# A change to a kernel

A Trainium2 kernel in raw Bass. Each change is traced through the code before it is run; then its result is given, and at the end why.

## The inputs

From the reference program:

~~~python
kernel_name = 'mk_conv_seq_d4_conv_nchw256_r4_36d872'
~~~

The reference program's inputs, by name, type and shape:

~~~text
x: float32 [4, 64, 16, 16]
L0_conv_Wq: float32 [32, 64]
L0_conv_bq: float32 [32]
L0_conv_Wk: float32 [32, 64]
L0_conv_bk: float32 [32]
L0_conv_Wv: float32 [64, 64]
L0_conv_bv: float32 [64]
L1_conv_Wf: float32 [8, 64]
L1_conv_bf: float32 [8]
L1_conv_Wg: float32 [8, 64]
L1_conv_bg: float32 [8]
L1_conv_Wh: float32 [64, 64]
L1_conv_bh: float32 [64]
L1_conv_gamma: float32 [1]
L2_conv_Wq: float32 [64, 64]
L2_conv_Wk: float32 [64, 64]
L2_conv_Wv: float32 [64, 64]
L2_conv_gamma: float32 [1]
L3_conv_gn_w: float32 [64]
L3_conv_gn_b: float32 [64]
L3_conv_qkv_w: float32 [192, 64]
L3_conv_qkv_b: float32 [192]
L3_conv_proj_w: float32 [64, 64]
L3_conv_proj_b: float32 [64]
L3_conv_gproj_w: float32 [64, 64]
L3_conv_gproj_b: float32 [64]
~~~

## The kernel

This version passes the check below. Parts that the changes do not touch are left out, as marked.

~~~python
from contextlib import ExitStack
import numpy as np
import concourse.bass as bass
from concourse import mybir
B, C, N = 4, 64, 256
PAIRS = 2
P = 128
HALF = N // 2
HID0 = 32
HID1 = 8
HEADS, HD = 8, 8
GROUP = 2
# ... lines 13 to 15 left out
K_LOW = (1, 3)
QUAD = 32
MAXROW = KINDS3 * HD
HPG = P // QUAD
EPS = 1e-5
# ... lines 21 to 27 stand in the diff
        "gn_w", "gn_b", "proj_b", "gproj_b"]
def places():
    at, where, spans = 0, {}, []
    for group in GROUPS:
        first = at
# ... lines 33 to 51 left out
def conv_attention_chain(nc: bass.Bass, x: bass.AP, pack: bass.AP, out: bass.AP):
    f32, f32r = mybir.dt.float32, mybir.dt.float32r
    ALU, ACT, AX = mybir.AluOpType, mybir.ActivationFunctionType, mybir.AxisListType
# ... lines 55 to 57 left out
    A_ORDER, BC_ORDER = layer3_bank_items()
    A_ITEM = {item: n for n, item in enumerate(A_ORDER)}
    BC_ITEM = {item: n for n, item in enumerate(BC_ORDER)}
    R = range(PAIRS)
    with ExitStack() as ctx:
        def sb(name, shape, dt=f32):
            return ctx.enter_context(nc.sbuf_tensor(name, shape, dt))
        def pair_sb(name, shape, dt=f32):
            return [sb(f"{name}{p}", shape, dt) for p in R]
        def pair_sem(name):
            return [ctx.enter_context(nc.semaphore(f"{name}{p}")) for p in R]
        W = sb("W", [P, width])
        def w(name):
            a, n = where[name]
            return W[:, a:a + n]
        def col(name):
            a = where["cols"][0] + COLS.index(name)
            return W[:, a:a + 1]
# ... lines 76 to 81 stand in the diff
        V = pair_sb("V", [P, 2, P])
        VS = pair_sb("VS", [P, 2, P])
        M1 = pair_sb("M1", [P, N], f32r)
        F1 = pair_sb("F1", [C, N], f32r)
        G1 = pair_sb("G1", [C, N], f32r)
        NM = [[sb(f"NM{p}{b}", [P, 2]) for b in range(2)] for p in R]
        SUM = [[sb(f"SUM{p}{b}", [P, 2]) for b in range(2)] for p in R]
        RS = [[sb(f"RS{p}{b}", [P, 2]) for b in range(2)] for p in R]
        E = [[sb(f"E{p}{b}", [P, 2, N]) for b in range(2)] for p in R]
        ET = [[sb(f"ET{p}{b}", [P, 2, N]) for b in range(2)] for p in R]
        ST6 = pair_sb("ST6", [P, 6])
        MV = pair_sb("MV", [P, 2])
        GM = pair_sb("GM", [P, 8])
        half_pow = sb("half_pow", [P, 1])
        XN = pair_sb("XN", [P, N])
# ... lines 97 to 99 left out
        QKS = [[sb(f"QKS{p}{i}", [P, 2, N], f32r) for i in range(3)] for p in R]
        KM = [[sb(f"KM{p}{i}", [P, HPG, N], f32r) for i in range(3)] for p in R]
# ... lines 102 to 109 left out
        OT = pair_sb("OT", [P, N])
        Y = pair_sb("Y", [P, N])
        PS = [ctx.enter_context(nc.psum_tensor(f"PS{p}", [P, 2048], f32)) for p in R]
        bank_a = [PS[p][:, 0:512] for p in R]
        bank_b = [PS[p][:, 512:1024] for p in R]
        bank_c = [PS[p][:, 1024:1536] for p in R]
        bank_d = [PS[p][:, 1536:2048] for p in R]
        bank_bc = [PS[p][:, 512:1536] for p in R]
        x_loaded = pair_sem("x_loaded")
        w_loaded = [ctx.enter_context(nc.semaphore(f"w_loaded{g}")) for g in range(len(GROUPS))]
        prep_vector = ctx.enter_context(nc.semaphore("prep_vector"))
# ... lines 121 to 126 stand in the diff
        exps = pair_sem("exps")
        recips = pair_sem("recips")
        divided = pair_sem("divided")
        turned = pair_sem("turned")
        turned_out = pair_sem("turned_out")
        turned_out1 = pair_sem("turned_out1")
        mixed = pair_sem("mixed")
        x_new = pair_sem("x_new")
        stat = pair_sem("stat")
        group_mean, rstd, xn_out, gfeat_made = (pair_sem(n) for n in
                                                ("group_mean", "rstd", "xn_out", "gfeat_made"))
        q_high, q_low, k_high, k_low = (pair_sem(n) for n in ("q_high", "q_low", "k_high", "k_low"))
        a_full, bc_full = pair_sem("a_full"), pair_sem("bc_full")
        maxima3, max_high = pair_sem("maxima3"), pair_sem("max_high")
        max_parts, aug_out = pair_sem("max_parts"), pair_sem("aug_out")
        stack_out, km_out = pair_sem("stack_out"), pair_sem("km_out")
        exps3, mixed3 = pair_sem("exps3"), pair_sem("mixed3")
        o_out, recips3, on_out, ot_out = (pair_sem(n) for n in ("o_out", "recips3", "on_out", "ot_out"))
# ... lines 145 to 161 left out
        def _(pool):
            for p in R:
                pool.memset(Ks[p][:, :, :], 0.0).then_inc(prep_pool, 1)
            for p in R:
                pool.memset(AUGW[p][:, :, :].bitcast(f32), 0.0).then_inc(prep_pool, 1)
                for b in range(2):
                    pool.memset(VA[p][b][:, :, :, :], 0.0).then_inc(prep_pool, 1)
            for k in sel:
                pool.memset(sel[k][:, :, :].bitcast(f32), 0.0).then_inc(prep_pool, 1)
            pool.memset(half_pow[:, :], -0.5).then_inc(prep_pool, 1)
            pool.wait_ge(prep_pool, ZEROED)
            for p in R:
                for b in range(2):
                    pool.memset(VA[p][b][:, :, :, HD:HD + 1], 1.0).then_inc(prep_pool, 1)
            pool.wait_ge(w_loaded[1], 16)
            pool.wait_ge(w_loaded[2], 16)
            pool.tensor_copy(ident_r[:, :], ident).then_inc(prep_pool, 1)
            fold = w("fold").rearrange("p (h d) -> p h d", d=HD)
            for side, low in (("q", Q_LOW), ("k", K_LOW)):
                for kind in range(KINDS3):
# ... lines 182 to 201 stand in the diff
                return t[rows, half * HALF:(half + 1) * HALF]
            def values(p, lhs, weights):
                for half in range(2):
                    mm = pe.matmul(bank_c[p][:, half * P:(half + 1) * P],
                                   lhs[:, half * HALF:(half + 1) * HALF], weights,
                                   start=True, stop=True)
                mm.then_inc(v_made[p], 1)
            def project(layer, p):
                if layer == 0:
                    pe.wait_ge(x_loaded[p], 16)
                    if p == 0:
                        pe.wait_ge(w_loaded[0], 16)
                else:
                    if p == 0:
                        pe.wait_ge(w_loaded[layer], 16)
                    pe.wait_ge(x_new[p], layer)
# ... lines 218 to 254 stand in the diff
                    pe.wait_ge(divided[p], 4)
                else:
                    pe.wait_ge(turned_out[p], layer // 2 + 1)
                    pe.wait_ge(turned_out1[p], layer // 2 + 1)
                lhs, rhs = (VS[p], E[p]) if layer == 1 else (V[p], ET[p])
                for m in range(2):
                    for b in range(2):
                        mm = pe.matmul(bank_c[p][b * C:(b + 1) * C, 0:N],
# ... lines 263 to 295 stand in the diff
                    return
                name, *at = A_ORDER[A_ITEM[item] - 1]
                if name == "score":
                    pe.wait_ge(maxima3[p], HPG * at[0] + at[1] + 1)
                elif name == "aug":
                    pe.wait_ge(aug_out[p], at[0] + 1)
                elif name == "turn":
                    pe.wait_ge(on_out[p], at[0] + 1)
                else:
                    pe.wait_ge(ot_out[p], 1)
# ... lines 306 to 316 left out
            def stacks(s, p):
# ... lines 318 to 320 left out
                if s == 0:
                    pe.wait_ge(prep_pool, PREPARED)
# ... lines 323 to 325 left out
                for i, (side, hi, lo) in enumerate((("q", QH, QL), ("k", KH, KL))):
                    for part, t in (("h", hi), ("l", lo)):
                        lhs = sel[side + part][rows, g * HPG:(g + 1) * HPG, :]
                        mm = pe.matmul(bank_b[p][:, i * N:(i + 1) * N],
                                       lhs.rearrange("c h r -> c (h r)"), t[p][rows, :],
                                       start=(part == "h"), stop=(part == "l"))
# ... lines 332 to 338 stand in the diff
                                   KM[p][s % 3][:, j, :], start=True, stop=True)
                mm.then_inc(a_full[p], 1)
            def max_rows(s, p):
                a_turn(p, ("aug", s))
                pe.wait_ge(max_parts[p], s + 1)
                for half in range(2):
                    mm = pe.matmul(bank_a[p][:, half * HALF:(half + 1) * HALF],
                                   AUGW[p][:, half, :], ident_r[:, :], start=True, stop=True)
                mm.then_inc(a_full[p], 1)
            def score_t(s, two, p):
# ... lines 349 to 370 left out
            def turn3(b, p):
                a_turn(p, ("turn", b))
                pe.wait_ge(o_out[p], b + 1)
                for half in range(2):
                    for g in range(2):
                        i = 2 * half + g
                        tp = pe.transpose(bank_a[p][:, i * P:(i + 1) * P],
                                          OS[p][:, g, half * HALF:(half + 1) * HALF], ident)
                tp.then_inc(a_full[p], 1)
            def back3(p):
                a_turn(p, ("back",))
                pe.wait_ge(on_out[p], 2)
                for half in range(2):
                    tp = pe.transpose(bank_a[p][:, half * HALF:(half + 1) * HALF],
                                      ON[p][:, half, :, :].rearrange("q b c -> q (b c)"), ident)
                tp.then_inc(a_full[p], 1)
            def out3(p):
                a_turn(p, ("out",))
# ... lines 389 to 478 stand in the diff
                act.wait_ge(bc_full[p], BC_ITEM[("stacks", s)] + 1)
                if s >= 3:
                    act.wait_ge(bc_full[p], BC_ITEM[("score_t", s - 3, 1)] + 1)
                act.activation(QKS[p][s % 3][:, 1, :], bank_b[p][:, N:2 * N], ACT.Identity,
                               bias=col("ones_rows")).then_inc(stack_out[p], 1)
                act.activation(QKS[p][s % 3][:, 0, :], bank_b[p][:, 0:N], ACT.Copy)\
                    .then_inc(stack_out[p], 1)
            def exps_t(s, two, p):
                act.wait_ge(bc_full[p], BC_ITEM[("score_t", s, two)] + 1)
                if s >= 2:
                    act.wait_ge(mixed3[p], s - 1)
                act.activation(E3[p][s % 2][two][:, :, :, :].rearrange("k j m q -> k (j m q)"),
                               bank_bc[p][:, :], ACT.Exp, scale=float(HD) ** -0.5)\
                    .then_inc(exps3[p], 1)
            def o_copy(b, p):
# ... lines 494 to 570 stand in the diff
                    .then_inc(turned_out1[p], 1)
            def residual(layer, p):
                dve.wait_ge(mixed[p], layer + 1)
                if layer == 0:
                    dve.tensor_tensor(X[p][:, :], bank_c[p][:, 0:N], X[p][:, :], ALU.add)\
                        .then_inc(x_new[p], 1)
# ... lines 577 to 596 stand in the diff
            def statistics(p):
# ... lines 598 to 631 stand in the diff
                    .then_inc(k_low[p], 1)
            def values3(p):
                dve.wait_ge(v_made[p], 4)
                if p == 0:
                    dve.wait_ge(prep_pool, PREPARED)
                for b in range(2):
                    src = bank_c[p][:, 0:N].rearrange("t (h b e d) -> t h b e d", h=2, b=2, d=HD)
                    bias = w("vb3")[:, 0:C].rearrange("t (e d) -> t e d", d=HD)
                    v = dve.tensor_tensor(VA[p][b][:, :, :, 0:HD], src[:, :, b],
                                          bias.unsqueeze(1).broadcast_to([P, 2, HEADS, HD]), ALU.add)
                v.then_inc(v_out[p], 1)
            def maxima_of(s, j, p):
                dve.wait_ge(a_full[p], A_ITEM[("score", s, j)] + 1)
                dve.tensor_reduce(NM3[p][:, :, j], bank_a[p].rearrange("q (h k) -> q h k", h=2),
                                  AX.X, ALU.max, negate=True).then_inc(maxima3[p], 1)
            def parts_of_maxima(s, p):
                dve.wait_ge(maxima3[p], 4 * s + 4)
                to = AUGW[p][:, :, :].rearrange("q h (j r) -> q h j r", r=QUAD)
                dve.tensor_copy(to[:, :, :, MAXROW], NM3[p][:, :, :]).then_inc(max_high[p], 1)
                dve.wait_ge(max_high[p], s + 1)
                dve.tensor_tensor(to[:, :, :, MAXROW + 1], NM3[p][:, :, :],
                                  to[:, :, :, MAXROW].bitcast(f32), ALU.subtract)\
                    .then_inc(max_parts[p], 1)
            def add_max_rows(s, p):
                dve.wait_ge(a_full[p], A_ITEM[("aug", s)] + 1)
                if s > 0:
                    dve.wait_ge(bc_full[p], BC_ITEM[("score_t", s - 1, 1)] + 1)
                dve.tensor_tensor(QSA[p][:, :], QKS[p][s % 3][:, 0, :].bitcast(f32),
                                  bank_a[p][:, 0:N], ALU.add)\
                    .then_inc(aug_out[p], 1)
            def divide3(b, p):
                item = A_ITEM[("turn", b)]
                dve.wait_ge(a_full[p], item + 1)
                src = bank_a[p].rearrange("q (i j r) -> q i j r", i=4, r=QUAD)
                dve.reciprocal(R3[p][:, :, :], src[:, :, :, HD]).then_inc(recips3[p], 1)
                dve.wait_ge(recips3[p], b + 1)
                for half in range(2):
                    d = dve.tensor_tensor(
                        ON[p][:, half, b, :].rearrange("q (i j d) -> q i j d", i=2, d=HD),
                        src[:, 2 * half:2 * half + 2, :, 0:HD],
# ... lines 672 to 707 stand in the diff
    def put(name, t):
        a, n = where[name]
        pack[:t.shape[0], a:a + t.shape[1]] = t
    def both(name, wt):
# ... lines 712 to 714 left out
    def column(name, v):
# ... lines 716 to 738 left out
    column("bk0", np.tile(np.concatenate([i["L0_conv_bk"], pad]), 2))
# ... lines 740 to 743 left out
    column("bq3", np.tile(qkv_b[0:C], 2))
    column("bk3", np.tile(qkv_b[C:2 * C], 2))
    for name, v in (("gn_w", i["L3_conv_gn_w"]), ("gn_b", i["L3_conv_gn_b"]),
                    ("proj_b", i["L3_conv_proj_b"]), ("gproj_b", i["L3_conv_gproj_b"])):
        column(name, np.tile(v, 2))
    rows = np.arange(P)
    column("low1", np.concatenate([np.isin(rows[:C] // HID1 % KINDS1, Q_LOW),
                                   np.isin(rows[:C] // HID1 % KINDS1, K_LOW)]))
    column("ones_rows", (rows % QUAD == MAXROW) | (rows % QUAD == MAXROW + 1))
# ... lines 753 to 758 stand in the diff
    import concourse.bacc as bacc
    from concourse.bass_utils import run_bass_kernel_spmd
    inputs = {k: np.asarray(v) for k, v in inputs.items()}
    arrays = {"x": np.ascontiguousarray(inputs["x"]), "pack": packed(inputs)}
# ... lines 763 to 768 left out
~~~

## The check

Each version is built for the chip and then run in the instruction-level simulator with its race detector on. The run must end, and the outputs must be finite and agree with the reference within bounds. A version can fail by a data race, a semaphore race, a deadlock, NaN or inf, wrong values, a read of memory that it has not written, or a refusal by the build. The simulator fills memory that was never written with NaN and refuses most reads of bytes that still belong to an earlier tile.

## Change 1, to the kernel above

~~~diff
--- before.py
+++ after.py
@@ -21,7 +21,7 @@
 GROUPS = [
     [("wq0", P), ("wk0", P), ("wv0", P), ("vb0", P), ("cols", 16)],
     [("ident", P), ("w1", P), ("wv1", P), ("vb1", P)],
-    [("wq2", P), ("wk2", P), ("wv2", P), ("fold", C), ("gavg", P), ("heads", HPG)],
+    [("wq2", P), ("wk2", P), ("wv2", P), ("fold", C), ("gavg", P), ("heads", HPG), ("eps", 2)],
     [("wq3", P), ("wk3", P), ("wv3", P), ("vb3", P), ("wg3", P), ("wp3", P)],
 ]
 COLS = ["bq0", "bk0", "b1", "low1", "gamma1", "gamma2", "bq3", "bk3", "ones_rows",
@@ -76,6 +76,7 @@
         ident = w("ident")
         ident_r = sb("ident_r", [P, P], f32r)
         low_bias1 = sb("low_bias1", [P, 1])
+        feature_bias = sb("feature_bias", [P, 2])
         X = pair_sb("X", [P, N])
         Qs = pair_sb("Q", [P, N])
         Ks = pair_sb("K", [P, 2, N])
@@ -121,6 +122,7 @@
         prep_pool = ctx.enter_context(nc.semaphore("prep_pool"))
         q_made, k_made, v_made = pair_sem("q_made"), pair_sem("k_made"), pair_sem("v_made")
         q_out, k_out, v_out = pair_sem("q_out"), pair_sem("k_out"), pair_sem("v_out")
+        k_out1 = pair_sem("k_out1")
         high_out = pair_sem("high_out")
         scores = pair_sem("scores")
         maxima = pair_sem("maxima")
@@ -182,20 +184,30 @@
                     part = side + ("l" if kind in low else "h")
                     pool.tensor_copy(sel[part][:, :, kind * HD:(kind + 1) * HD], fold)\
                         .then_inc(prep_pool, 1)
-            for p in R:
-                pool.wait_ge(stat[p], 5)
+            def group_rstd(p):
+                pool.wait_ge(stat[p], 4)
                 pool.tensor_tensor(GM[p][:, 3:4], GM[p][:, 2:3], half_pow[:, :], ALU.pow)\
                     .then_inc(rstd[p], 1)
-            for s in range(4):
-                for p in R:
-                    pool.wait_ge(stack_out[p], 2 * s + 2)
-                    if s >= 3:
-                        pool.wait_ge(bc_full[p], BC_ITEM[("score_t", s - 3, 1)] + 1)
+            def head_keys(s, p):
+                pool.wait_ge(stack_out[p], 2 * s + 1)
+                if s >= 3:
+                    pool.wait_ge(bc_full[p], BC_ITEM[("score_t", s - 3, 1)] + 1)
+                for two in range(2):
+                    heads = slice(2 * two, 2 * two + 2)
                     pool.tensor_tensor(
-                        KM[p][s % 3][:, :, :],
-                        QKS[p][s % 3][:, 1:2, :].bitcast(f32).broadcast_to([P, HPG, N]),
-                        w("heads").unsqueeze(2).broadcast_to([P, HPG, N]), ALU.mult)\
+                        KM[p][s % 3][:, heads, :],
+                        QKS[p][s % 3][:, 1:2, :].bitcast(f32).broadcast_to([P, 2, N]),
+                        w("heads")[:, heads].unsqueeze(2).broadcast_to([P, 2, N]), ALU.mult)\
                         .then_inc(km_out[p], 1)
+            group_rstd(0)
+            head_keys(0, 0)
+            group_rstd(1)
+            head_keys(1, 0)
+            head_keys(0, 1)
+            for s in range(2, 5):
+                if s < 4:
+                    head_keys(s, 0)
+                head_keys(s - 1, 1)
         @block.tensor
         def _(pe):
             def halves(t, rows, half):
@@ -218,37 +230,37 @@
                 if layer == 1:
                     pe.matmul(bank_a[p][:, 0:N], w("w1"), X[p][:, :], start=True, stop=True)\
                         .then_inc(q_made[p], 1)
-                    values(p, X[p], w("wv1"))
                     return
                 pe.matmul(bank_a[p][:, 0:N], w(f"wq{layer}"), X[p][:, :], start=True, stop=True)\
                     .then_inc(q_made[p], 1)
                 pe.matmul(bank_b[p][:, 0:N], w(f"wk{layer}"), X[p][:, :], start=True, stop=True)\
                     .then_inc(k_made[p], 1)
-                values(p, X[p], w(f"wv{layer}"))
-            def score(layer, p):
+            def score(layer, b, p):
                 pe.wait_ge(q_out[p], layer + 1)
+                if layer != 1:
+                    pe.wait_ge(k_out1[p], layer // 2 + 1)
                 pe.wait_ge(k_out[p], layer + 1)
-                for b, bank in enumerate((bank_a[p], bank_b[p])):
-                    if layer == 1:
-                        rows = slice(b * QUAD, (b + 1) * QUAD)
-                        lhs, rhs = F1[p], G1[p][rows, :]
-                    else:
-                        rows = slice(0, P)
-                        lhs, rhs = Qs[p], Ks[p][:, b, :]
-                    for half in range(2):
-                        mm = pe.matmul(bank[:, half * N:(half + 1) * N], halves(lhs, rows, half),
-                                       rhs, start=True, stop=True)
-                    mm.then_inc(scores[p], 1)
-            def turn(layer, p):
-                for b, bank in enumerate((bank_a[p], bank_b[p])):
-                    pe.wait_ge(divided[p], 2 * layer + b + 1)
-                    if layer == 0 and p == 0 and b == 0:
-                        pe.wait_ge(w_loaded[1], 16)
-                    for m in range(2):
-                        for n in range(2):
-                            tp = pe.transpose(bank[:, m * N + n * HALF:m * N + (n + 1) * HALF],
-                                              E[p][b][:, n, m * HALF:(m + 1) * HALF], ident)
-                    tp.then_inc(turned[p], 1)
+                if layer == 1:
+                    rows = slice(b * QUAD, (b + 1) * QUAD)
+                    lhs, rhs = F1[p], G1[p][rows, :]
+                else:
+                    rows = slice(0, P)
+                    lhs, rhs = Qs[p], Ks[p][:, b, :]
+                bank = (bank_a, bank_b)[b][p]
+                for half in range(2):
+                    mm = pe.matmul(bank[:, half * N:(half + 1) * N], halves(lhs, rows, half),
+                                   rhs, start=True, stop=True)
+                mm.then_inc(scores[p], 1)
+            def turn(layer, b, p):
+                bank = (bank_a, bank_b)[b][p]
+                pe.wait_ge(divided[p], 2 * layer + b + 1)
+                if layer == 0 and p == 0 and b == 0:
+                    pe.wait_ge(w_loaded[1], 16)
+                for m in range(2):
+                    for n in range(2):
+                        tp = pe.transpose(bank[:, m * N + n * HALF:m * N + (n + 1) * HALF],
+                                          E[p][b][:, n, m * HALF:(m + 1) * HALF], ident)
+                tp.then_inc(turned[p], 1)
             def mix(layer, p):
                 pe.wait_ge(v_out[p], layer + 1)
                 if layer == 1:
@@ -263,33 +275,33 @@
                                        lhs[:, m, b * C:(b + 1) * C], rhs[b][:, m, :],
                                        start=(m == 0), stop=(m == 1))
                 mm.then_inc(mixed[p], 1)
-            for layer in range(3):
-                project(layer, 0)
-                if layer > 0:
-                    mix(layer - 1, 1)
-                score(layer, 0)
-                project(layer, 1)
-                if layer != 1:
-                    turn(layer, 0)
-                score(layer, 1)
-                mix(layer, 0)
-                if layer != 1:
-                    turn(layer, 1)
+            def half_layer(layer, p, before, o):
+                project(layer, p)
+                if before in (0, 2):
+                    turn(before, 0, o)
+                values(p, X[p], w(f"wv{layer}"))
+                score(layer, 0, p)
+                if before in (0, 2):
+                    turn(before, 1, o)
+                score(layer, 1, p)
+                if before is not None:
+                    mix(before, o)
             def group_means(p):
                 pe.wait_ge(stat[p], 2)
-                pe.matmul(bank_d[p][:, 0:2], w("gavg"), MV[p][:, :], start=True, stop=True)\
+                pe.matmul(bank_d[p][:, 0:2], w("gavg"), MV[p][:, :], start=True, stop=False)
+                pe.matmul(bank_d[p][:, 0:2], w("gavg"), w("eps"), start=False, stop=True)\
                     .then_inc(group_mean[p], 1)
             def project3(p):
                 if p == 0:
                     pe.wait_ge(w_loaded[3], 16)
                 pe.wait_ge(xn_out[p], 1)
-                pe.matmul(bank_d[p][:, 0:1], w("wg3"), GM[p][:, 6:7], start=True, stop=True)\
-                    .then_inc(gfeat_made[p], 1)
                 pe.matmul(bank_a[p][:, 0:N], w("wq3"), XN[p][:, :], start=True, stop=True)\
                     .then_inc(q_made[p], 1)
                 pe.matmul(bank_b[p][:, 0:N], w("wk3"), XN[p][:, :], start=True, stop=True)\
                     .then_inc(k_made[p], 1)
-                values(p, XN[p], w("wv3"))
+                pe.wait_ge(stat[p], 7)
+                pe.matmul(bank_d[p][:, 0:1], w("wg3"), GM[p][:, 6:7], start=True, stop=True)\
+                    .then_inc(gfeat_made[p], 1)
             def a_turn(p, item):
                 if A_ITEM[item] == 0:
                     pe.wait_ge(q_low[p], 1)
@@ -332,7 +344,7 @@
                 mm.then_inc(bc_full[p], 1)
             def score3(s, j, p):
                 a_turn(p, ("score", s, j))
-                pe.wait_ge(km_out[p], s + 1)
+                pe.wait_ge(km_out[p], 2 * s + j // 2 + 1)
                 for half in range(2):
                     mm = pe.matmul(bank_a[p][:, half * N:(half + 1) * N],
                                    QKS[p][s % 3][:, 0, half * HALF:(half + 1) * HALF],
@@ -389,90 +401,120 @@
                 pe.wait_ge(ot_out[p], 1)
                 pe.matmul(bank_a[p][:, 0:N], w("wp3"), OT[p][:, :], start=True, stop=True)\
                     .then_inc(a_full[p], 1)
+            half_layer(0, 0, None, 1)
+            half_layer(0, 1, 0, 0)
+            half_layer(1, 0, 0, 1)
+            half_layer(1, 1, 1, 0)
+            half_layer(2, 0, 1, 1)
+            half_layer(2, 1, 2, 0)
+            turn(2, 0, 1)
             group_means(0)
+            turn(2, 1, 1)
+            project3(0)
             mix(2, 1)
-            project3(0)
+            values(0, XN[0], w("wv3"))
+            stacks(0, 0)
+            score3(0, 0, 0)
             group_means(1)
-            stacks(0, 0)
+            score3(0, 1, 0)
+            stacks(1, 0)
             project3(1)
+            values(1, XN[1], w("wv3"))
+            score3(0, 2, 0)
+            score3(0, 3, 0)
             stacks(0, 1)
-            for s in range(5):
-                now, before = s < 4, s > 0
-                for p in R:
-                    if now:
+            max_rows(0, 0)
+            for g in range(1, 6):
+                steps = [(p, g - p) for p in R]
+                if g == 5:
+                    turn3(1, 0)
+                for p, s in steps:
+                    if s < 4:
                         score3(s, 0, p)
-                    if before:
+                    if 1 <= s <= 4:
                         score_t(s - 1, 0, p)
-                for p in R:
-                    if now:
+                for p, s in steps:
+                    if s < 4:
                         score3(s, 1, p)
                     if s < 3:
                         stacks(s + 1, p)
-                for p in R:
-                    if now:
+                if g == 5:
+                    back3(0)
+                for p, s in steps:
+                    if s < 4:
                         score3(s, 2, p)
-                    if before:
+                    if 1 <= s <= 4:
                         score_t(s - 1, 1, p)
-                for p in R:
-                    if now:
+                if g == 5:
+                    out3(0)
+                for p, s in steps:
+                    if s < 4:
                         score3(s, 3, p)
-                    if before:
-                        mix3(s - 1, p, 0)
-                for p in R:
-                    if now:
+                    if 1 <= s <= 4:
+                        mix3(s - 1, 0, p)
+                        mix3(s - 1, 1, p)
+                    if s < 4:
                         max_rows(s, p)
-                    if before:
-                        mix3(s - 1, p, 1)
-                if s == 2:
-                    for p in R:
+                for p, s in steps:
+                    if s == 2:
                         turn3(0, p)
-            for step in (lambda p: turn3(1, p), back3, out3):
-                for p in R:
-                    step(p)
+            turn3(1, 1)
+            back3(1)
+            out3(1)
         @block.scalar
         def _(act):
             def queries(layer, p):
                 if layer == 0 and p == 0:
                     act.wait_ge(prep_vector, 1)
                 act.wait_ge(q_made[p], layer + 1)
+                if layer == 1:
+                    act.activation(M1[p][:, :], bank_a[p][:, 0:N], ACT.Identity,
+                                   bias=low_bias1[:, :], scale=col("low1")).then_inc(high_out[p], 1)
+                    return
+                rows = slice(C, P)
                 if layer == 0:
                     act.activation(Qs[p][:, :], bank_a[p][:, 0:N], ACT.Identity, bias=col("bq0"))\
                         .then_inc(q_out[p], 1)
-                elif layer == 1:
-                    act.activation(M1[p][:, :], bank_a[p][:, 0:N], ACT.Identity,
-                                   bias=low_bias1[:, :], scale=col("low1")).then_inc(high_out[p], 1)
+                    act.wait_ge(k_made[p], 1)
+                    act.wait_ge(prep_pool, p + 1)
+                    act.activation(Ks[p][rows, 1, :], bank_b[p][rows, 0:N], ACT.Identity,
+                                   bias=col("bk0")[rows, :]).then_inc(k_out1[p], 1)
                 else:
                     act.activation(Qs[p][:, :], bank_a[p][:, 0:N], ACT.Copy).then_inc(q_out[p], 1)
-                    act.wait_ge(v_made[p], 3)
-                    act.activation(V[p][:, :, :].rearrange("t h c -> t (h c)"), bank_c[p][:, 0:N],
-                                   ACT.Copy).then_inc(v_out[p], 1)
-            def exponents(layer, p):
-                for b, bank in enumerate((bank_a[p], bank_b[p])):
-                    act.wait_ge(maxima[p], 2 * layer + b + 1)
-                    for half in range(2):
-                        e = act.activation(E[p][b][:, half, :], bank[:, half * N:(half + 1) * N],
-                                           ACT.Exp, bias=NM[p][b][:, half:half + 1],
-                                           accum_out=SUM[p][b][:, half:half + 1])
-                    e.then_inc(exps[p], 1)
+                    act.wait_ge(k_made[p], 2)
+                    act.activation(Ks[p][rows, 1, :], bank_b[p][rows, 0:N], ACT.Copy)\
+                        .then_inc(k_out1[p], 1)
+            def values2(p):
+                act.wait_ge(v_made[p], 3)
+                act.activation(V[p][:, :, :].rearrange("t h c -> t (h c)"), bank_c[p][:, 0:N],
+                               ACT.Copy).then_inc(v_out[p], 1)
+            def exponents(layer, b, p):
+                bank = (bank_a, bank_b)[b][p]
+                act.wait_ge(maxima[p], 2 * layer + b + 1)
+                for half in range(2):
+                    e = act.activation(E[p][b][:, half, :], bank[:, half * N:(half + 1) * N],
+                                       ACT.Exp, bias=NM[p][b][:, half:half + 1],
+                                       accum_out=SUM[p][b][:, half:half + 1])
+                e.then_inc(exps[p], 1)
             def turned_copy(layer, p):
                 act.wait_ge(turned[p], 2 * (layer // 2) + 1)
                 act.activation(ET[p][0][:, :, :].rearrange("m h n -> m (h n)"), bank_a[p][:, :],
                                ACT.Copy).then_inc(turned_out[p], 1)
-            for layer in range(3):
-                queries(layer, 0)
-                exponents(layer, 0)
-                queries(layer, 1)
-                if layer != 1:
-                    turned_copy(layer, 0)
-                exponents(layer, 1)
-                if layer != 1:
-                    turned_copy(layer, 1)
+            def half_layer(layer, p, before, o):
+                if before is not None:
+                    exponents(before, 1, o)
+                queries(layer, p)
+                if before in (0, 2):
+                    turned_copy(before, o)
+                if layer == 2:
+                    values2(p)
+                exponents(layer, 0, p)
             def high_parts(p):
                 act.wait_ge(q_made[p], 4)
                 act.activation(QH[p][:, :], bank_a[p][:, 0:N], ACT.Identity, bias=col("bq3"))\
                     .then_inc(q_high[p], 1)
                 act.wait_ge(k_made[p], 3)
-                act.wait_ge(stat[p], 11)
+                act.wait_ge(stat[p], 8)
                 act.activation(KH[p][:, :], bank_b[p][:, 0:N], ACT.Identity, bias=GM[p][:, 2:3])\
                     .then_inc(k_high[p], 1)
             def stack_copy(s, p):
@@ -494,77 +536,90 @@
                 act.wait_ge(mixed3[p], 2 * (b + 1))
                 act.activation(OS[p][:, :, :].rearrange("r g n -> r (g n)"), bank_d[p][:, :],
                                ACT.Copy).then_inc(o_out[p], 1)
-            for p in R:
-                high_parts(p)
-                stack_copy(0, p)
-            for s in range(5):
-                for p in R:
-                    if s > 0:
+            def ot_copy(p):
+                act.wait_ge(a_full[p], A_ITEM[("back",)] + 1)
+                act.activation(OT[p][:, :], bank_a[p][:, 0:N], ACT.Copy).then_inc(ot_out[p], 1)
+            act.preload_act_table(ACT.Exp)
+            half_layer(0, 0, None, 1)
+            half_layer(0, 1, 0, 0)
+            half_layer(1, 0, 0, 1)
+            half_layer(1, 1, 1, 0)
+            half_layer(2, 0, 1, 1)
+            half_layer(2, 1, 2, 0)
+            exponents(2, 1, 1)
+            turned_copy(2, 1)
+            high_parts(0)
+            stack_copy(0, 0)
+            stack_copy(1, 0)
+            high_parts(1)
+            stack_copy(0, 1)
+            for g in range(1, 6):
+                steps = [(p, g - p) for p in R]
+                for p, s in steps:
+                    if 1 <= s <= 4:
                         exps_t(s - 1, 0, p)
-                for p in R:
+                for p, s in steps:
                     if s < 3:
                         stack_copy(s + 1, p)
-                for p in R:
-                    if s > 0:
+                if g == 5:
+                    ot_copy(0)
+                for p, s in steps:
+                    if 1 <= s <= 4:
                         exps_t(s - 1, 1, p)
-                if s in (2, 4):
-                    for p in R:
+                for p, s in steps:
+                    if s in (2, 4):
                         o_copy(s // 2 - 1, p)
-            for p in R:
-                act.wait_ge(a_full[p], A_ITEM[("back",)] + 1)
-                act.activation(OT[p][:, :], bank_a[p][:, 0:N], ACT.Copy).then_inc(ot_out[p], 1)
+            ot_copy(1)
         @block.vector
         def _(dve):
             dve.wait_ge(w_loaded[0], 16)
             dve.tensor_tensor(low_bias1[:, :], col("b1"), col("low1"), ALU.mult)\
                 .then_inc(prep_vector, 1)
-            def keys_and_values(layer, p):
+            for i, name in enumerate(("bk3", "proj_b")):
+                dve.scalar_tensor_tensor(feature_bias[:, i:i + 1], col("gproj_b"), 0.1, col(name),
+                                         ALU.mult, ALU.add).then_inc(prep_vector, 1)
+            def keys(layer, p):
                 if layer == 1:
                     dve.wait_ge(high_out[p], 1)
                     for dst, rows, done in ((F1, slice(0, C), q_out), (G1, slice(C, P), k_out)):
                         dve.scalar_tensor_tensor(dst[p][:, :], bank_a[p][rows, 0:N],
                                                  col("b1")[rows, :], M1[p][rows, :].bitcast(f32),
                                                  ALU.add, ALU.subtract).then_inc(done[p], 1)
+                    return
+                dve.wait_ge(k_made[p], layer // 2 + 1)
+                rows = slice(0, C)
+                if layer == 0:
+                    dve.wait_ge(prep_pool, p + 1)
+                    dve.tensor_scalar(Ks[p][rows, 0, :], bank_b[p][rows, 0:N],
+                                      col("bk0")[rows, :], None, ALU.add).then_inc(k_out[p], 1)
                 else:
-                    dve.wait_ge(k_made[p], layer // 2 + 1)
-                    if layer == 0:
-                        dve.wait_ge(prep_pool, p + 1)
-                    for b in range(2):
-                        rows = slice(b * C, (b + 1) * C)
-                        if layer == 0:
-                            k = dve.tensor_scalar(Ks[p][rows, b, :], bank_b[p][rows, 0:N],
-                                                  col("bk0")[rows, :], None, ALU.add)
-                        else:
-                            k = dve.tensor_copy(Ks[p][rows, b, :], bank_b[p][rows, 0:N])
-                    k.then_inc(k_out[p], 1)
-                if layer < 2:
-                    dve.wait_ge(v_made[p], layer + 1)
-                    bias = w(f"vb{layer}").unsqueeze(1).broadcast_to([P, 2, P])
-                    dve.tensor_tensor(V[p][:, :, :], bank_c[p][:, 0:N].rearrange(
-                        "t (h c) -> t h c", h=2), bias, ALU.add).then_inc(v_out[p], 1)
-            def row_maxima(layer, p):
-                for b, bank in enumerate((bank_a[p], bank_b[p])):
-                    i = 2 * layer + b
-                    dve.wait_ge(scores[p], i + 1)
-                    dve.tensor_reduce(NM[p][b][:, :], bank.rearrange("r (h c) -> r h c", h=2), AX.X,
-                                      ALU.max, negate=True).then_inc(maxima[p], 1)
-            def divide(layer, p):
-                for b in range(2):
-                    i = 2 * layer + b
-                    dve.wait_ge(exps[p], i + 1)
-                    dve.reciprocal(RS[p][b][:, :], SUM[p][b][:, :]).then_inc(recips[p], 1)
-                    dve.wait_ge(recips[p], i + 1)
-                    if layer == 1:
-                        cols = slice(b * C, (b + 1) * C)
-                        dve.wait_ge(v_out[p], 2)
-                        dve.tensor_tensor(VS[p][:, :, cols], V[p][:, :, cols],
-                                          RS[p][b][:, :].unsqueeze(2).broadcast_to([P, 2, C]),
-                                          ALU.mult).then_inc(divided[p], 1)
-                    else:
-                        for half in range(2):
-                            d = dve.tensor_scalar(E[p][b][:, half, :], E[p][b][:, half, :],
-                                                  RS[p][b][:, half:half + 1], None, ALU.mult)
-                        d.then_inc(divided[p], 1)
+                    dve.tensor_copy(Ks[p][rows, 0, :], bank_b[p][rows, 0:N]).then_inc(k_out[p], 1)
+            def add_value_bias(layer, p):
+                dve.wait_ge(v_made[p], layer + 1)
+                bias = w(f"vb{layer}").unsqueeze(1).broadcast_to([P, 2, P])
+                dve.tensor_tensor(V[p][:, :, :], bank_c[p][:, 0:N].rearrange(
+                    "t (h c) -> t h c", h=2), bias, ALU.add).then_inc(v_out[p], 1)
+            def row_maxima(layer, b, p):
+                bank = (bank_a, bank_b)[b][p]
+                dve.wait_ge(scores[p], 2 * layer + b + 1)
+                dve.tensor_reduce(NM[p][b][:, :], bank.rearrange("r (h c) -> r h c", h=2), AX.X,
+                                  ALU.max, negate=True).then_inc(maxima[p], 1)
+            def divide(layer, b, p):
+                i = 2 * layer + b
+                dve.wait_ge(exps[p], i + 1)
+                dve.reciprocal(RS[p][b][:, :], SUM[p][b][:, :]).then_inc(recips[p], 1)
+                dve.wait_ge(recips[p], i + 1)
+                if layer == 1:
+                    cols = slice(b * C, (b + 1) * C)
+                    dve.wait_ge(v_out[p], 2)
+                    dve.tensor_tensor(VS[p][:, :, cols], V[p][:, :, cols],
+                                      RS[p][b][:, :].unsqueeze(2).broadcast_to([P, 2, C]),
+                                      ALU.mult).then_inc(divided[p], 1)
+                else:
+                    for half in range(2):
+                        d = dve.tensor_scalar(E[p][b][:, half, :], E[p][b][:, half, :],
+                                              RS[p][b][:, half:half + 1], None, ALU.mult)
+                    d.then_inc(divided[p], 1)
             def turned_copy(layer, p):
                 dve.wait_ge(turned[p], 2 * (layer // 2) + 2)
                 dve.tensor_copy(ET[p][1][:, :, :].rearrange("m h n -> m (h n)"), bank_b[p][:, :])\
@@ -577,20 +632,20 @@
                 else:
                     dve.scalar_tensor_tensor(X[p][:, :], bank_c[p][:, 0:N], col(f"gamma{layer}"),
                                              X[p][:, :], ALU.mult, ALU.add).then_inc(x_new[p], 1)
-            for layer in range(3):
-                keys_and_values(layer, 0)
-                if layer > 0:
-                    residual(layer - 1, 1)
-                row_maxima(layer, 0)
-                divide(layer, 0)
-                keys_and_values(layer, 1)
-                row_maxima(layer, 1)
-                if layer != 1:
-                    turned_copy(layer, 0)
-                residual(layer, 0)
-                divide(layer, 1)
-                if layer != 1:
-                    turned_copy(layer, 1)
+            def half_layer(layer, p, before, o):
+                if before is not None:
+                    divide(before, 0, o)
+                keys(layer, p)
+                if before is not None:
+                    divide(before, 1, o)
+                if layer < 2:
+                    add_value_bias(layer, p)
+                if before in (0, 2):
+                    turned_copy(before, o)
+                row_maxima(layer, 0, p)
+                row_maxima(layer, 1, p)
+                if before is not None:
+                    residual(before, o)
             def small(p, n, ins):
                 ins.then_inc(stat[p], 1)
                 dve.wait_ge(stat[p], n)
@@ -598,34 +653,38 @@
                 dve.wait_ge(x_new[p], 3)
                 small(p, 1, dve.bn_stats(ST6[p][:, :], X[p][:, :]))
                 small(p, 2, dve.bn_aggr(MV[p][:, :], ST6[p][:, :]))
+            def group_variance(p):
+                m = GM[p]
+                dve.wait_ge(group_mean[p], 1)
+                small(p, 3, dve.tensor_tensor(m[:, 0:1], MV[p][:, 0:1], bank_d[p][:, 0:1],
+                                              ALU.subtract))
+                small(p, 4, dve.scalar_tensor_tensor(m[:, 2:3], m[:, 0:1], m[:, 0:1],
+                                                     bank_d[p][:, 1:2], ALU.mult, ALU.add))
             def normalise(p):
                 m = GM[p]
-                dve.wait_ge(group_mean[p], 1)
-                small(p, 3, dve.tensor_tensor(m[:, 0:1], bank_d[p][:, 0:1], MV[p][:, 0:1],
-                                              ALU.subtract))
-                small(p, 4, dve.tensor_tensor(m[:, 1:2], m[:, 0:1], m[:, 0:1], ALU.mult))
-                small(p, 5, dve.scalar_tensor_tensor(m[:, 2:3], bank_d[p][:, 1:2], EPS, m[:, 1:2],
-                                                     ALU.add, ALU.add))
                 dve.wait_ge(rstd[p], 1)
-                small(p, 6, dve.tensor_tensor(m[:, 4:5], m[:, 3:4], col("gn_w"), ALU.mult))
-                small(p, 7, dve.tensor_tensor(m[:, 7:8], bank_d[p][:, 0:1], m[:, 4:5], ALU.mult))
-                small(p, 8, dve.tensor_tensor(m[:, 5:6], col("gn_b"), m[:, 7:8], ALU.subtract))
-                small(p, 9, dve.scalar_tensor_tensor(m[:, 6:7], MV[p][:, 0:1], m[:, 4:5],
-                                                     m[:, 5:6], ALU.mult, ALU.add))
-                dve.tensor_scalar(XN[p][:, :], X[p][:, :], m[:, 4:5], m[:, 5:6], ALU.mult, ALU.add)\
-                    .then_inc(xn_out[p], 1)
+                small(p, 5, dve.tensor_tensor(m[:, 4:5], m[:, 3:4], col("gn_w"), ALU.mult))
+                small(p, 6, dve.scalar_tensor_tensor(m[:, 5:6], bank_d[p][:, 0:1], m[:, 4:5],
+                                                     col("gn_b"), ALU.mult, ALU.subtract))
+                dve.tensor_scalar(XN[p][:, :], X[p][:, :], m[:, 4:5], m[:, 5:6], ALU.mult,
+                                  ALU.subtract).then_inc(xn_out[p], 1)
+                dve.scalar_tensor_tensor(m[:, 6:7], MV[p][:, 0:1], m[:, 4:5], m[:, 5:6],
+                                         ALU.mult, ALU.subtract).then_inc(stat[p], 1)
             def global_feature(p):
                 m = GM[p]
                 dve.wait_ge(gfeat_made[p], 1)
-                small(p, 10, dve.tensor_scalar(m[:, 0:1], bank_d[p][:, 0:1], col("gproj_b"), 0.1,
-                                               ALU.add, ALU.mult))
-                small(p, 11, dve.tensor_tensor(m[:, 2:3], m[:, 0:1], col("bk3"), ALU.add))
-                small(p, 12, dve.tensor_tensor(m[:, 1:2], m[:, 0:1], col("proj_b"), ALU.add))
-            def low_parts(p):
+                if p == 0:
+                    dve.wait_ge(prep_vector, 3)
+                for column, i in ((2, 0), (1, 1)):
+                    dve.scalar_tensor_tensor(m[:, column:column + 1], bank_d[p][:, 0:1], 0.1,
+                                             feature_bias[:, i:i + 1], ALU.mult, ALU.add)\
+                        .then_inc(stat[p], 1)
+            def low_queries(p):
                 dve.wait_ge(q_high[p], 1)
                 dve.scalar_tensor_tensor(QL[p][:, :], bank_a[p][:, 0:N], col("bq3"),
                                          QH[p][:, :].bitcast(f32), ALU.add, ALU.subtract)\
                     .then_inc(q_low[p], 1)
+            def low_keys(p):
                 dve.wait_ge(k_high[p], 1)
                 dve.scalar_tensor_tensor(KL[p][:, :], bank_b[p][:, 0:N], GM[p][:, 2:3],
                                          KH[p][:, :].bitcast(f32), ALU.add, ALU.subtract)\
@@ -672,36 +731,62 @@
                         R3[p][:, 2 * half:2 * half + 2, :].unsqueeze(3).broadcast_to([P, 2, HPG, HD]),
                         ALU.mult)
                 d.then_inc(on_out[p], 1)
-            statistics(0)
-            residual(2, 1)
-            normalise(0)
-            statistics(1)
-            global_feature(0)
-            low_parts(0)
-            values3(0)
-            normalise(1)
-            global_feature(1)
-            low_parts(1)
-            values3(1)
-            for s in range(4):
-                for j in range(HPG - 1):
-                    for p in R:
-                        maxima_of(s, j, p)
-                maxima_of(s, HPG - 1, 0)
-                parts_of_maxima(s, 0)
-                maxima_of(s, HPG - 1, 1)
-                parts_of_maxima(s, 1)
-                for p in R:
-                    add_max_rows(s, p)
-                if s == 2:
-                    for p in R:
-                        divide3(0, p)
-            for p in R:
-                divide3(1, p)
-            for p in R:
+            def result(p):
                 dve.wait_ge(a_full[p], A_ITEM[("out",)] + 1)
                 dve.scalar_tensor_tensor(Y[p][:, :], bank_a[p][:, 0:N], GM[p][:, 1:2], X[p][:, :],
                                          ALU.add, ALU.add).then_inc(y_out[p], 1)
+            half_layer(0, 0, None, 1)
+            half_layer(0, 1, 0, 0)
+            half_layer(1, 0, 0, 1)
+            half_layer(1, 1, 1, 0)
+            half_layer(2, 0, 1, 1)
+            half_layer(2, 1, 2, 0)
+            statistics(0)
+            divide(2, 0, 1)
+            group_variance(0)
+            divide(2, 1, 1)
+            normalise(0)
+            turned_copy(2, 1)
+            global_feature(0)
+            low_queries(0)
+            low_keys(0)
+            residual(2, 1)
+            values3(0)
+            statistics(1)
+            maxima_of(0, 0, 0)
+            group_variance(1)
+            maxima_of(0, 1, 0)
+            normalise(1)
+            global_feature(1)
+            low_queries(1)
+            maxima_of(0, 2, 0)
+            low_keys(1)
+            maxima_of(0, 3, 0)
+            parts_of_maxima(0, 0)
+            values3(1)
+            add_max_rows(0, 0)
+            for g in range(1, 6):
+                steps = [(p, g - p) for p in R]
+                if g == 5:
+                    divide3(1, 0)
+                for j in range(HPG - 1):
+                    for p, s in steps:
+                        if s < 4:
+                            maxima_of(s, j, p)
+                for p, s in steps:
+                    if s < 4:
+                        maxima_of(s, HPG - 1, p)
+                        parts_of_maxima(s, p)
+                for p, s in steps:
+                    if s < 4:
+                        add_max_rows(s, p)
+                for p, s in steps:
+                    if s == 2:
+                        divide3(0, p)
+                if g == 5:
+                    result(0)
+            divide3(1, 1)
+            result(1)
 def packed(i):
     where, _, width = places()
     pack = np.zeros((P, width), np.float32)
@@ -753,6 +838,7 @@
     put("heads", rows[:, None] // QUAD == np.arange(HPG))
     put("ident", np.eye(P))
     put("fold", np.eye(C)[rows % C])
+    put("eps", np.tile([0.0, EPS], (P, 1)))
     put("gavg", (rows[:, None] // GROUP == rows[None, :] // GROUP) / GROUP)
     return pack
 def kernel(**inputs):
~~~

### Trace

1. The diff, hunk by hunk.
- `GROUPS`: adds a 2-column `eps` to group 2.
- `feature_bias` [P, 2] and the semaphore pair `k_out1` are new.
- Pool: `group_rstd` waits `stat` 4. `head_keys` waits `stack_out` 2s+1 (was 2s+2) and writes `KM` in two halves, each incrementing `km_out`.
- PE: `score` and `turn` are split by b (banks a and b). `values` moves (bank c). `half_layer` skews the pairs. `group_means` has two matmuls in bank d, and `project3` is reordered.
- `score3`: waits `km_out` 2s + j//2 + 1. The PE layer-3 schedule is skewed and the `mix3` arguments are reordered.
- ACT: writes `Ks[rows 64:128, 1]`; `exponents` is split, `values2` is separate, `high_parts` waits `stat` 8.
- DVE: `keys`, `add_value_bias`, `group_variance`, `normalise`, `global_feature`, `low_queries`/`low_keys` and `result` are new or changed, with a new schedule.
- `packed` puts `eps`.

2. Is `Ks` ordered with two writers? DVE writes rows 0:64 of plane 0 and ACT rows 64:128 of plane 1, both after `prep_pool` p+1. They read bank b in different quadrants. The Trainium skill's page on PSUM says that accesses in different quadrants of one bank do not collide. PE waits `k_out1` layer//2+1, so 1 and 2 at layers 0 and 2, and `k_out` 1 and 3. Both producers are covered.

3. Does the first skewed trip deadlock? PE in `half_layer(0,1,0,0)` projects pair 1, then waits `divided[0]` 1. DVE needs `exps[0]` 1, which ACT posts at the end of its first half layer from `maxima[0]` 1. `score(0,0,1)` needs ACT's `queries(0,1)`, which follows `exponents(0,1,0)`, fed by `maxima[0]` 2. `turn(0,1,0)` needs `divided[0]` 2, which precedes `add_value_bias(0,1)`. `mix(0,0)` needs `turned_out` and `turned_out1`, fed by `turned[0]` 1 and 2. No cycle.

4. A middle trip, `half_layer(1,1,1,0)`: `project(1,1)` waits `x_new[1]` 1, posted by `residual(0,1)` in the preceding DVE half layer. DVE's `divide(1,0,0)` waits `exps[0]` 3, posted at the end of ACT's preceding half. `mix(1,0)` needs `divided[0]` 4 and `v_out[0]` 2. It runs. Bank c is rewritten by `values` only after `project` has seen `x_new`, hence after the residual's read.

5. The last trip and the join: `turn(2,0,1)` needs `divided[1]` 5. DVE issues `statistics(0)`, then `divide(2,0,1)`, then `group_variance(0)`, and PE has `group_means(0)` after that turn. `turn(2,1,1)` takes `divided[1]` 6, and `project3(0)` waits `xn_out` and `stat` 7. DVE reaches `turned_copy(2,1)` before `global_feature(0)`, and `residual(2,1)` comes after `mix(2,1)` can be issued. No cycle.

6. Arithmetic of the group norm. `gavg` rows sum to 1, so adding `gavg`.T @ `eps` with `start=False` puts EPS in column 1 and 0 in column 0. `m[:,5]` is now mean·scale − gn_b, and both users subtract it. `stat` runs 1 to 4, then 5, 6, 7 (feature), 8 and 9. ACT waits 8, the write of `m[:,2]`. `feature_bias` gives 0.1·gproj_b + bk3 or proj_b, matching the old 0.1·(g + gproj_b) plus that bias. The wait on `prep_vector` 3 covers it. The values agree.

7. Overwrite of bank d by the feature matmul: `stat` 7 follows DVE's last read of the group mean in `normalise`. Closed.

8. `KM` counts: `head_keys(s,p)` posts two increments, and heads 0 and 1 need 2s+1 while heads 2 and 3 need 2s+2. For s=0 that is 1, 1, 2, 2; for s=3 it is 7, 7, 8, 8. The head slices match `KM[p][s % 3][:, j, :]`.

9. What did the lowered `stack_out` wait carry? ACT's `stack_copy` writes `QKS[p][s % 3][:, 1, :]` first and increments `stack_out` (to 2s+1), then writes `QKS[p][s % 3][:, 0, :]` from bank b and increments to 2s+2. Pool reads only `QKS[p][s % 3][:, 1:2, :]`, so 2s+1 is enough for Pool itself.

10. Who else relied on 2s+2? `score3` reads `QKS[p][s % 3][:, 0, half * HALF:(half + 1) * HALF]`. Its waits are `a_turn(p, ("score", s, j))` and `km_out`. Formerly `km_out` s+1 implied `stack_out` 2s+2, so the query plane was finished. Now for s=0, j=0, p=0: `km_out[0]` ≥ 1 implies only `stack_out[0]` ≥ 1. `a_turn` for item 0 waits `q_low[0]` 1 and returns, and `q_low` comes before `stacks(0, 0)`, whose output ACT copies. PE's program has `values(0, XN[0], ...)`, `stacks(0, 0)`, `score3(0, 0, 0)` with nothing between.

11. Could any other edge cover plane 0? No wait on `stack_out` stands between `stacks(0,0)` and that score, and a wait for the second copy cannot sit inside `stacks(0,0)`, since the copy waits on the stacks' own `bc_full`. Pool waits on nothing else of ACT. The ACT write of plane 0 is issued after the increment that Pool consumed, so its completion lies outside that chain. Nothing orders it before the PE read. The Trainium skill's architecture page says engines run in parallel and synchronise only through semaphores, so Pool's longer duration is no ordering. The access pair ACT write and PE read of `QKS[0][0][:, 0, :]` stays open.

12. Would the read also yield NaN? ACT's second copy is 256 elements, while Pool's first half handles 512 elements with two inputs at a lower rate, so the data probably lands in time. Values would likely be right, with the race reported by the detector.

13. Remaining: the `mix3` call order changes from `(s - 1, p, 0)` to `(s - 1, 0, p)`. Its definition is left out, so nothing rests on it. Per-pair bank order is kept: pair 0 issues stacks 0, 1, `score_t(0,0)`, stacks 2, `score_t(0,1)` as before; `turn3(1,0)` at g=5 follows its last mix at g=4.

14. Weighing: layers 0 to 2 and the group norm trace clean. The unordered query plane exists on every schedule and first appears at `score3(0, 0, 0)`. The forecast is a data race on `QKS`, since `km_out` no longer implies the second stack copy.

Verdict before the run: it fails with a data race (chance of passing: 8 in 100).

### Result

The version failed with a data race.

~~~text
RaceCondition: Single-core race (core 0)
READ(QKS00) without proper synchronization with prior op WRITE(QKS00) which is Activation instruction #44, but this READ is only synchronized with Activation instructions through #43.
Prior Instruction I-813 : ACT Activation out=[dt.float32r@QKS00_set:[[512, 128], [1, 256]]] in=[dt.float32@PS0_set+512:[[2048, 128], [1, 256]], 0, 1, 0] func=ActivationFunctionType.Copy  update:S[stack_out0]++1
Current Instruction I-315 :  PE Matmult wait:S[km_out0]>=1 out=[dt.float32@PS0_set:[[2048, 128], [1, 256]]] in=[dt.float32r@KM00_set:[[1024, 128], [1, 256]], dt.float32r@QKS00_set:[[512, 128], [1, 128]]] start_tensor_calc=True stop_tensor_calc=True tile_size=(128, 128) tile_position=(0, 0) 
~~~

## Trying a fix

Steps 9 to 11 found this: Activation #44, `I-813`, is the second copy of `stack_copy(0, 0)` into `QKS00`, with `stack_out0`; matmul `I-315` waits only `km_out0` >= 1, which reaches #43. `score3` must itself wait for count 2s+2; Pool may keep its early start.

~~~diff
--- before.py
+++ after.py
@@ -345,4 +345,5 @@
             def score3(s, j, p):
                 a_turn(p, ("score", s, j))
+                pe.wait_ge(stack_out[p], 2 * s + 2)
                 pe.wait_ge(km_out[p], 2 * s + j // 2 + 1)
                 for half in range(2):
~~~

Count 2s+2 is posted by the plane-0 copy itself, so every score matmul follows that write. `add_max_rows` then inherits the order through `a_full`. `stack_copy` has no wait between its two copies, so once the key plane is posted the query plane follows and no new cycle arises. The remaining risk is a second fault that this race hid, in the left-out `bc_full` turns or in `mix3`, whose argument order is not printed. Chance of passing: 84 in 100.

The patched version passed the check.

The run confirms that the added wait removes the race and that no second fault fails the check; the patched version was not run on a chip. The patch cures the fault. It repeats one count for all four `j`, where the wait at `j` = 0 would do, and gives up only the unsafe overlap of the scores with the query copy. Putting Pool's wait back to 2s+2 would also mend it, but would lose Pool's early start.

## Why change 1 failed

A semaphore wait covers only the reads and writes that the awaited increment is ordered after. In the passing kernel Pool waited for `2 * s + 2`, both stack copies, before it incremented `km_out`, so PE's wait on `km_out` also covered the query plane.

The deciding rule comes from the Trainium skill's architecture page: engines synchronize only through semaphores, and unsynchronized access to the same memory is a real hazard. A chip could read a stale query plane; whether timing would hide it was not tested.

The trace in hindsight. The forecast of the trace was right, and steps 9 to 11 decided it. Step 12's "probably lands in time" is a guess about timing that the result does not settle. Step 13 rests nothing on the left-out `mix3` definition. The patched version keeps the changes that steps 2 to 8 closed, and its pass agrees with those closings in the simulator.

To carry over. When a change lowers the semaphore value that an intermediate engine waits for, list the later reads and writes on other engines that were ordered through that engine's own semaphore, and check which of the producer's reads and writes the old, higher value covered for them and whether another wait still covers those.
